# A change to a kernel

A Trainium2 kernel in raw Bass. Each change is traced through the code before it is run; then its result is given, and at the end why.

## The inputs

From the reference program:

~~~python
kernel_name = 'mk_decoder_preln_d1_seqx_r8_1df686'
~~~

The reference program's inputs, by name, type and shape:

~~~text
x: float32 [8, 128, 512]
ctx_4096: float32 [8, 128, 512]
L0_attn_Wq: float32 [512, 512]
L0_attn_Wk: float32 [128, 512]
L0_attn_Wv: float32 [128, 512]
L0_attn_Wo: float32 [512, 512]
L0_xattn_Wq: float32 [512, 4096]
L0_xattn_Wk: float32 [512, 1024]
L0_xattn_Wv: float32 [512, 1024]
L0_xattn_Wo: float32 [4096, 512]
L0_xattn_q_norm_w: float32 [128]
L0_xattn_k_norm_w: float32 [128]
L0_ffn_weight_q4: int32 [8192, 16]
L0_ffn_weight_scale: float32 [8192, 1]
L0_ffn_bias: float32 [512]
~~~

## The kernel

This version passes the check below. Parts that the changes do not touch are left out, as marked.

~~~python
from contextlib import ExitStack
import concourse.bass as bass
from concourse import mybir
ALU = mybir.AluOpType
ACT = mybir.ActivationFunctionType
AX = mybir.AxisListType
F32 = mybir.dt.float32
F32R = mybir.dt.float32r
BF16 = mybir.dt.bfloat16
I32 = mybir.dt.int32
P = 128
B, S, D = 8, 128, 512
C = D // P
H, KVH, HD = 32, 8, 16
G = H // KVH
HALF = HD // 2
XKVH, XG, XD = 8, 4, 128
KV = 2 * S
LN_EPS, RMS_EPS = 1e-5, 1e-6
NEG = -3.3895313892515355e38
WARM_UP = 32
def wait(eng, sem, count):
    if not (isinstance(count, int) and count <= 0):
        eng.wait_ge(sem, count)
# ... lines 25 to 36 left out
def split_matmuls(pe, out, parts, start=True, stop=True):
    terms = [(a, b) for lh, ll, rh, rl in parts for a, b in ((lh, rh), (lh, rl), (ll, rh))]
    for i, (lhsT, rhs) in enumerate(terms):
        mm = pe.matmul(out, lhsT, rhs, start=start and i == 0, stop=stop and i == len(terms) - 1)
    return mm
def high_parts_first(pe, out, parts, low, count, start=True, stop=True):
# ... lines 43 to 46 left out
    for i, (_, ll, rh, _) in enumerate(parts):
        mm = pe.matmul(out, ll, rh, start=False, stop=stop and i == len(parts) - 1)
    return mm
def self_attention(nc, mem, io):
    E = S // 2
# ... lines 52 to 54 left out
    HALVES = (slice(0, H // 2), slice(H // 2, H))
    with ExitStack() as ctx:
        def sb(name, shape, dt=F32):
            return ctx.enter_context(nc.sbuf_tensor(name, shape, dt))
        def ps(name, shape=(P, 512)):
            return ctx.enter_context(nc.psum_tensor(name, list(shape), F32))
        def signals(names):
            return [ctx.enter_context(nc.semaphore(name)) for name in names.split()]
        norm_w = sb("norm_w", [P, 2])
        ctx_raw = sb("ctx_raw", [P, 512])
        raw_qo, raw_kv, wq, wkv = mem["raw_wq"], mem["raw_wkv"], mem["wq"], mem["wkv"]
        wo = [sb(f"a_wo_{x}", [P, G, D], F32R) for x in ("hi", "lo")]
        cos = sb("cos", [P, 2, HD])
        sin = sb("sin", [P, 2, HD])
# ... lines 69 to 77 left out
        xnT = [sb(f"a_xnT_{x}", [P, C, S], F32R) for x in ("hi", "lo")]
        xn2 = sb("a_xn2", [P, D])
        rot_c = sb("rot_c", [P, H + KVH, HD])
        rot_s = sb("rot_s", [P, H + KVH, HD])
        rot = sb("rot", [P, H + KVH, HD])
        q_stack = sb("q_stack", [P, H, 4, HD], F32R)
        k_stack = sb("k_stack", [P, KVH, 2, 2, HD], F32R)
        qT = sb("a_qT", [P, 4, 2, 2, S], F32R)
        kT = [sb(f"a_kT{i}", [P, KVH // 2, 2, S], F32R) for i in range(2)]
        v_pad = [sb(f"a_v_pad{i}", [P, 2 * (P + HD)]) for i in range(2)]
        v_low = [sb(f"a_v_low{i}", [P, 2 * (P + HD)]) for i in range(2)]
        neg_max = sb("a_neg_max", [P, 2, 2 * G])
        total = sb("a_total", [P, H])
        inv = sb("a_inv", [P, H])
        p = sb("a_p", [P, 2, 512])
        pT = sb("a_pT", [P, UNITS, 512])
        inv_wide = sb("a_inv_wide", [P, G, KVH, HD])
        invT = sb("a_invT", [P, G, S])
        o = invT
        oT = [sb(f"a_oT_{x}", [P, G, S], F32R) for x in ("hi", "lo")]
        acc, xT, cT, ident, minus_half = mem["x"], mem["xT"], mem["cT"], mem["ident"], mem["minus_half"]
        ps_s = [mem["ps_kv"], mem["ps_q"]]
        ps_pT = [ps(f"a_ps_pT{i}") for i in range(2)]
        ps_o = ps("a_ps_o")
        ps_t = ps("a_ps_t")
        ps_u = ps("a_ps_u")
        ps_w = ps("a_ps_w")
        x0_in, x1_in, x_in, wkv_in, tab_in, wo_in, ctx_in, *wq_in = signals("x0_in x1_in x_in awkv_in tab_in awo_in ctx_in awq0_in awq1_in")
        (xnT_ps, q_ps, kv_ps, qTu_ps, qTt_ps, kT_ps, s_ps, pT_ps, pv_ps, invT_ps, y_ps, x2T_ps) = signals(
            "xnT_ps q_ps kv_ps qTu_ps qTt_ps kT_ps s_ps pT_ps pv_ps invT_ps y_ps x2T_ps")
        exp_done, xn_hi, q_hi, qT_sb, kT1_sb, invT_sb, o_hi, x2_hi = signals("exp_done xn_hi q_hi qT_sb kT1_sb invT_sb o_hi x2_hi")
        (stats_ok, moments_ok, xn_ok, w_hi, w_lo, wo_hi, wo_lo, xn_lo, max_ok, q_roped, k_roped, v_ok, q_lo) = signals(
            "stats_ok moments_ok xn_ok aw_hi aw_lo awo_hi awo_lo xn_lo max_ok q_roped k_roped v_ok q_lo")
        (pT_sb, kT0_sb, inv_ok, wide_ok, o_ok, o_lo, acc_ok, stats2_ok, moments2_ok, xn2_ok, x2_lo) = signals(
            "pT_sb kT0_sb inv_ok wide_ok o_ok o_lo acc_ok stats2_ok moments2_ok xn2_ok x2_lo")
        (zeroed, consts, var_eps, rstd_ok, var2_eps, rstd2_ok, q_rot, k_rot, k_hi, k_lo, ctx_hi, ctx_lo) = signals(
            "zeroed consts var_eps rstd_ok var2_eps rstd2_ok q_rot k_rot k_hi k_lo ctx_hi ctx_lo")
# ... lines 115 to 120 stand in the diff
                return [G * (4 * c + 2 * r + h) + 2 * m for c in range(2) for m in range(2) for r in range(2)]
            return [G * (4 * (TILE[k] % 2) + 2 * r + h) + 2 * m + 1 for m in range(2) for r in range(2)]
        def halves_apart(tile, at):
            return tile[:].rearrange("p (m u a q) -> p m a u q", m=2, u=2, a=2)[:, at // 2, at % 2]
        @block.sync
        def _(sp):
            sp.dma_start(acc[:, 0, :], io["x"][0]).then_inc(x0_in, 16)
            for c in (0, 2):
                sp.dma_start(raw_qo[:, c:c + 2, :], io["a_wq"][:, c:c + 2, :]).then_inc(wq_in[c // 2], 16)
            sp.dma_start(raw_kv[:], io["a_wkv"]).then_inc(wkv_in, 16)
            sp.dma_start(acc[:, 1, :], io["x"][1]).then_inc(x1_in, 16)
            sp.dma_start(cos[:], io["cos"]).then_inc(tab_in, 16)
            sp.dma_start(sin[:], io["sin"]).then_inc(tab_in, 16)
            sp.dma_start(acc[:, 2:B, :], io["x"][2:B].rearrange("b s d -> s b d")).then_inc(x_in, 16)
            sp.wait_ge(w_lo, 2)
            sp.dma_start(raw_qo[:], io["a_wo"]).then_inc(wo_in, 16)
            for n in range(B):
                wait(sp, ctx_lo, n)
                sp.dma_start(ctx_raw[:], io["ctxT"][n]).then_inc(ctx_in, 16)
                if n == B - 3:
# ... lines 141 to 147 left out
        def _(pool):
            pool.memset(minus_half[:], -0.5).then_inc(zeroed, 1)
            pool.memset(ident[:], 0.0).then_inc(zeroed, 1)
            pool.wait_ge(zeroed, 2)
            pool.affine_select(out=ident[:], in_=ident[:], compare_op=ALU.not_equal, fill=1.0, base=0,
                               pattern=[[-1, P]], channel_multiplier=1).then_inc(ident_ok, 1)
            def rstd_1(i, rows):
                pool.wait_ge(moments_ok, i + 1)
                pool.tensor_scalar(rstd[:, rows], moments[:, rows, 1], LN_EPS, None, ALU.add).then_inc(var_eps, 1)
                pool.wait_ge(var_eps, i + 1)
                pool.tensor_tensor(rstd[:, rows], rstd[:, rows], minus_half[:, rows], ALU.pow).then_inc(rstd_ok, 1)
# ... lines 159 to 173 left out
            pool.tensor_copy(ident16[:], ident[:]).then_inc(consts, 1)
# ... lines 175 to 177 left out
            def rotate_queries(m, half=None):
                rows = slice(0, H) if m else HALVES[half]
                pool.wait_ge(q_roped, m + 2 if m else half + 1)
                if m:
                    pool.wait_ge(q_lo, m + 1)
                pool.tensor_tensor(rot[:, rows, :], rot_c[:, rows, :], rot_s[:, rows, :], ALU.add).then_inc(q_rot, 1)
            def rotate_keys(m):
                pool.wait_ge(k_roped, m + 1)
                wait(pool, kT_ps, m)
                pool.tensor_tensor(rot[:, H:, :], rot_c[:, H:, :], rot_s[:, H:, :], ALU.add).then_inc(k_rot, 1)
                c, s, keys = (t[:, H:, :].unsqueeze(2).broadcast_to([P, KVH, 2, HD]) for t in (rot_c, rot_s, rot))
# ... lines 189 to 203 left out
            def cross_weights_low(i):
                w, raw = ((wkv, raw_kv), (wq, raw_qo))[i]
# ... lines 206 to 227 left out
        def _(act):
            def xn_high(m):
                act.wait_ge(xnT_ps, m + 1)
                act.activation(xnT[0][:], ps_t[:], ACT.Copy).then_inc(xn_hi, 1)
            def queries_high(m, half=None):
                rows = slice(0, H) if m else HALVES[half]
                act.wait_ge(q_rot, m + 2 if m else half + 1)
                wait(act, qTu_ps, 2 * m)
                wait(act, qTt_ps, 2 * m)
                act.activation(q_stack[:, rows, 0:2, :], rot[:, rows, :].unsqueeze(2).broadcast_to([P, rows.stop - rows.start, 2, HD]),
                               ACT.Copy).then_inc(q_hi, 1)
            def query_tiles(m, i):
                act.wait_ge((qTu_ps, qTt_ps)[i % 2], 2 * m + i // 2 + 1)
                act.activation(qT[:, i], (ps_t if i % 2 else ps_u)[:], ACT.Copy).then_inc(qT_sb, 1)
            def key_tiles(m):
                act.wait_ge(kT_ps, m + 1)
                act.activation(kT[m % 2][E:P, :, 1, :], ps_w[E:P, :].rearrange("p (h s) -> p h s", s=S), ACT.Copy).then_inc(kT1_sb, 1)
            def exps(n, k):
# ... lines 246 to 250 left out
                for t, at in enumerate(total_columns(k)):
                    e = act.activation(p[:, k % 2, t * width:(t + 1) * width], ps_s[k % 2][:, t * width:(t + 1) * width], ACT.Exp,
                                       bias=neg_max[:, k % 2, t:t + 1], accum_out=total[:, at:at + 1])
                e.then_inc(exp_done, 1)
            def inverse_transposed(n):
                act.wait_ge(invT_ps, n + 1)
                wait(act, o_lo, n)
                act.activation(invT[:], ps_u[:], ACT.Copy).then_inc(invT_sb, 1)
            def output_high(n):
                act.wait_ge(o_ok, n + 1)
                act.activation(oT[0][:], o[:], ACT.Copy).then_inc(o_hi, 1)
            def x2_high(n):
                act.wait_ge(x2T_ps, n + 1)
                act.activation(xT[0][:, :, n * S:(n + 1) * S], ps_t[:].rearrange("p (c s) -> p c s", c=C),
                               ACT.Copy).then_inc(x2_hi, 1)
            def query_weights_high(c):
                half = slice(2 * c, 2 * c + 2)
                act.wait_ge(wq_in[c], 16)
                act.activation(wq[0][:, half, :], raw_qo[:, half, :], ACT.Copy).then_inc(w_hi, 1)
            query_weights_high(0)
            xn_high(0)
            query_weights_high(1)
            act.wait_ge(wkv_in, 16)
            act.activation(wkv[0][:], raw_kv[:], ACT.Copy).then_inc(wkv_hi, 1)
# ... lines 275 to 289 stand in the diff
                    key_tiles(0)
                if after:
                    query_tiles(n + 1, 0)
                if after and now:
                    key_tiles(n + 1)
                if now:
                    exps(n, 5)
                if after:
                    query_tiles(n + 1, 1)
                if n == -1:
                    act.wait_ge(wo_in, 16)
                    act.activation(wo[0][:], raw_qo[:], ACT.Copy).then_inc(wo_hi, 1)
                if after:
                    query_tiles(n + 1, 2)
                if n >= 1:
                    x2_high(n - 1)
                if now:
                    inverse_transposed(n)
                if after:
                    exps(n + 1, 0)
                if now:
# ... lines 311 to 315 left out
        @block.vector
        def _(dve):
            def normalised(m):
                dve.wait_ge(rstd_ok, (1, 2, 3, 3, 4, 4, 4, 4)[m])
                wait(dve, xnT_ps, m)
                dve.tensor_scalar(xn[:], acc[:, m, :], moments[:, m, 0:1], rstd[:, m:m + 1],
                                  ALU.subtract, ALU.mult).then_inc(xn_ok, 1)
            def xn_low(m):
                dve.wait_ge(xn_hi, m + 1)
                dve.tensor_tensor(xnT[1][:], ps_t[:].rearrange("p (c s) -> p c s", c=C), f32(xnT[0][:]),
                                  ALU.subtract).then_inc(xn_lo, 1)
            def rope(source, lo, hi, which, done):
                rows = source.rearrange("p (h d) -> p h d", d=HD)
                def table(t, a, b):
                    return t[:, which, a:b].unsqueeze(1).broadcast_to([P, hi - lo, b - a])
                dve.tensor_tensor(rot_c[:, lo:hi, :], rows, table(cos, 0, HD), ALU.mult)
                dve.tensor_tensor(rot_s[:, lo:hi, 0:HALF], rows[:, :, HALF:], table(sin, 0, HALF), ALU.mult)
                dve.tensor_tensor(rot_s[:, lo:hi, HALF:], rows[:, :, 0:HALF], table(sin, HALF, HD),
                                  ALU.mult).then_inc(done, 1)
            def rope_queries(m, half=None):
                dve.wait_ge(q_ps, m + 1)
# ... lines 337 to 352 stand in the diff
                    spread = v_low[m % 2][E * r:E * r + E].rearrange("p (h w) -> p h w", h=2)[:, :, 0:P].rearrange(
                        "p h (c r w) -> p h c r w", c=2, r=2)
                    i = dve.tensor_copy(spread[:, :, :, r, 0:HD], rows[0:E, :, :, r, :])
                i.then_inc(v_ok, 1)
            def queries_low(m, half=None):
                rows = slice(0, H) if m else HALVES[half]
                dve.wait_ge(q_hi, m + 2 if m else half + 1)
                dve.tensor_tensor(q_stack[:, rows, 2:4, :], rot[:, rows, :].unsqueeze(2).broadcast_to([P, rows.stop - rows.start, 2, HD]),
                                  f32(q_stack[:, rows, 0:2, :]), ALU.subtract).then_inc(q_lo, 1)
            def key_tiles(m):
                dve.wait_ge(kT_ps, m + 1)
                dve.wait_ge(kT1_sb, m + 1)
                dve.tensor_copy(kT[m % 2][0:E, :, 0, :], ps_w[0:E, :].rearrange("p (h s) -> p h s", s=S)).then_inc(kT0_sb, 1)
            def maxima(n, k):
                dve.wait_ge(s_ps, UNITS * n + k + 1)
                blocks = 8 if k in LOWER else 4
                dve.tensor_reduce(neg_max[:, k % 2, 0:blocks], ps_s[k % 2][:].rearrange("p (t s) -> p t s", t=blocks),
                                  AX.X, ALU.max, negate=True).then_inc(max_ok, 1)
            def probs_transposed(n, k):
                dve.wait_ge(pT_ps, UNITS * n + k + 1)
                wait(dve, pv_ps, 2 * n - 1 + k // UNITS_PER_HALF)
                dve.tensor_copy(pT[:, k], ps_pT[k % 2][:]).then_inc(pT_sb, 1)
            def inverse_totals(n):
# ... lines 376 to 379 left out
                dve.tensor_copy(inv_wide[:], inv[:].rearrange("p (j x) -> p x j", x=G).unsqueeze(3)
                                .broadcast_to([P, G, KVH, HD])).then_inc(wide_ok, 1)
            def output(n):
                dve.wait_ge(invT_sb, n + 1)
                dve.wait_ge(pv_ps, 2 * (n + 1))
                dve.tensor_tensor(o[:], ps_o[:].rearrange("p (g s) -> p g s", g=G), invT[:], ALU.mult).then_inc(o_ok, 1)
# ... lines 386 to 388 left out
            def residual(n):
                dve.wait_ge(y_ps, n + 1)
                dve.tensor_tensor(acc[:, n, :], ps_w[:], acc[:, n, :], ALU.add).then_inc(acc_ok, 1)
# ... lines 392 to 404 left out
            def cross_weights_high(i):
                w, raw = ((wkv, raw_kv), (wq, raw_qo))[i]
                dve.wait_ge(xw_in, 32)
                dve.wait_ge((kv_ps, q_ps)[i], B)
                dve.tensor_copy(w[0][:], raw[:]).then_inc(xw_hi, 1)
            def statistics(rows):
                for b in rows:
                    dve.bn_stats(stats[:, b, :], acc[:, b, :]).then_inc(stats_ok, 1)
                dve.wait_ge(stats_ok, rows[-1] + 1)
                for b in rows:
                    i = dve.bn_aggr(moments[:, b, :], stats[:, b, :])
                i.then_inc(moments_ok, 1)
            def query_weights_low(c):
                half = slice(2 * c, 2 * c + 2)
                dve.wait_ge(w_hi, c + 1)
                dve.tensor_tensor(wq[1][:, half, :], raw_qo[:, half, :], f32(wq[0][:, half, :]), ALU.subtract).then_inc(w_lo, 1)
            dve.wait_ge(x0_in, 16)
            statistics(range(1))
            normalised(0)
            query_weights_low(0)
            xn_low(0)
            query_weights_low(1)
            dve.wait_ge(wkv_hi, 1)
            dve.tensor_tensor(wkv[1][:], raw_kv[:], f32(wkv[0][:]), ALU.subtract).then_inc(wkv_lo, 1)
            dve.wait_ge(x1_in, 16)
            statistics(range(1, 2))
            normalised(1)
            dve.wait_ge(tab_in, 32)
            for n in range(-1, B + 1):
                now, after, later = 0 <= n < B, n + 1 < B, n + 2 < B
# ... lines 435 to 443 stand in the diff
                    maxima(n, 3)
                    probs_transposed(n, 0)
                    probs_transposed(n, 1)
                if later and n >= 0:
                    normalised(n + 2)
                if n >= 1:
                    residual(n - 1)
                if now:
                    maxima(n, 4)
                if after and now:
# ... lines 454 to 460 stand in the diff
                    statistics(range(2, 4))
                    queries_low(0, 1)
                if n == 0:
                    statistics(range(4, B))
                if after:
                    key_tiles(n + 1)
                if now:
                    maxima(n, 5)
                if n >= 1:
                    statistics_2(n - 1)
                if now:
                    probs_transposed(n, 3)
                    probs_transposed(n, 4)
                if n >= 1:
                    normalised_2(n - 1)
                if now:
                    inverse_totals(n)
# ... lines 478 to 488 stand in the diff
                    x2_low(n - 1)
                if now:
# ... lines 491 to 497 stand in the diff
                    dve.tensor_tensor(wo[1][:], raw_qo[:], f32(wo[0][:]), ALU.subtract).then_inc(wo_lo, 1)
                if now:
                    output_low(n)
                if after:
                    maxima(n + 1, 2)
                if n == B - 2:
                    cross_weights_high(1)
            dve.wait_ge(norm_in, 32)
            dve.scalar_tensor_tensor(mem["key_scale"][:], norm_w[:, 0:1], float(XD) ** -0.5, norm_w[:, 1:2],
                                     ALU.mult, ALU.mult).then_inc(scale_ok, 1)
        @block.tensor
        def _(pe):
            ident_halves = ident[:].rearrange("p (u q) -> p u q", u=2)
            def xn_transposed(m):
                pe.wait_ge(xn_ok, m + 1)
                wait(pe, xn_lo, m)
                wait(pe, qT_sb, 4 * m - 4)
# ... lines 515 to 520 stand in the diff
                wait(pe, qT_sb, 4 * m - 1)
                wait(pe, invT_sb, m - 1)
                split_matmuls(pe, ps_u[:], [(xnT[0][:, c, :], xnT[1][:, c, :], wq[0][:, c, :], wq[1][:, c, :])
                                            for c in range(C)]).then_inc(q_ps, 1)
# ... lines 525 to 533 stand in the diff
                pe.wait_ge(q_lo, m + 2 if m or i > 1 else 1)
                if i == 1:
                    wait(pe, qT_sb, 4 * m)
                    if m + 1 < B:
                        pe.wait_ge(xn_lo, m + 2)
                if i == 2:
                    pe.wait_ge(qT_sb, 4 * m + 1)
                if i == 3:
                    pe.wait_ge(qT_sb, 4 * m + 2)
                    wait(pe, x2_lo, m - 1)
                tile = ps_t if i % 2 else ps_u
                for h in range(4):
                    pair = q_stack[:, 8 * i + 2 * h:8 * i + 2 * h + 2].rearrange("p h a d -> p (h a d)")
                    mm = pe.transpose(halves_apart(tile, h), f32(pair), ident_halves)
                mm.then_inc((qTu_ps, qTt_ps)[i % 2], 1)
            def key_tiles(m):
                pe.wait_ge(k_lo, m + 1)
                pe.wait_ge(v_ok, m + 1)
                wait(pe, acc_ok, m - 1)
                for h in range(4):
                    pair = k_stack[:, 2 * h:2 * h + 2].rearrange("p r b a d -> p (r b a d)")
                    mm = pe.transpose(ps_w[:, h * S:(h + 1) * S], f32(pair), ident[:])
                mm.then_inc(kT_ps, 1)
            def scores(n, k):
                pe.wait_ge(qT_sb, 4 * n + (1, 2, 2, 3, 4, 4)[k])
                pe.wait_ge(kT0_sb, n + 1)
                pe.wait_ge(kT1_sb, n + 1)
                wait(pe, exp_done, UNITS * n + k - 1)
                tile, keys = ps_s[k % 2], kT[n % 2]
                if k in LOWER:
                    h = k // UNITS_PER_HALF
                    for c in range(2):
                        for m in range(2):
                            at = (2 * c + m) * S
                            pe.matmul(tile[:, at:at + S].rearrange("p (r s) -> p r s", r=2), qT[:, 2 * h + c, m, 0],
                                      keys[:, 2 * h + c, :, 0:E], start=at == 0, stop=False)
                    mm = pe.matmul(tile[:], ident16[:], mask[:].rearrange("p t s -> p (t s)"), start=False, stop=True)
                else:
                    for m in range(2):
                        pe.matmul(tile[:, 2 * m * S:(2 * m + 2) * S], qT[:, TILE[k], m, 1],
                                  keys[:, TILE[k]].rearrange("p r s -> p (r s)"), start=m == 0, stop=False)
                    mm = pe.matmul(tile[:].rearrange("p (t s) -> p t s", t=4)[:, :, E:], ident16[:], mask[:, 0:4, :],
                                   start=False, stop=True)
                mm.then_inc(s_ps, 1)
# ... lines 578 to 583 stand in the diff
                mm.then_inc(pT_ps, 1)
            def values(n, h):
                pe.wait_ge(pT_sb, UNITS * n + UNITS_PER_HALF * (h + 1))
# ... lines 587 to 592 stand in the diff
                        at = P * h + 32 * t
                        moving = pT[:, UNITS_PER_HALF * h + t // 2, 256 * (t % 2):256 * (t % 2 + 1)]
                        mm = pe.matmul(outs[32 * t:32 * t + 32, 1], v_pad[n % 2][:, at:at + 32],
                                       moving.rearrange("p (g s) -> p g s", g=G), start=False, stop=False, tile_position=(0, 32 * t))
                    return mm
                def lower_rows():
                    for c in range(2):
                        at = P * h + 64 * c
                        moving = pT[:, LOWER[h], 256 * c:256 * (c + 1)]
                        mm = pe.matmul(outs[64 * c:64 * c + 64, 0], v_low[n % 2][:, at:at + 64],
                                       moving.rearrange("p (g s) -> p g s", g=G), start=h == 0, stop=h == 1, tile_position=(0, 64 * c))
                    return mm
                if h == 0:
                    lower_rows()
                    mm = upper_rows()
                else:
                    upper_rows()
                    mm = lower_rows()
                mm.then_inc(pv_ps, 1)
            def inverse_transposed(n):
                pe.wait_ge(wide_ok, n + 1)
# ... lines 614 to 616 left out
                for x in range(G):
                    m, u = x // 2, x % 2
                    out = ps_u[:].rearrange("p (m a u q) -> p m u a q", m=2, a=2, u=2)[:, m, u]
                    mm = pe.transpose(out, inv_wide[:, x].rearrange("p j d -> p (j d)"), ident_halves)
                mm.then_inc(invT_ps, 1)
            def project_output(n):
                pe.wait_ge(wo_lo, 1)
                pe.wait_ge(o_lo, n + 1)
                if n + 2 < B:
                    pe.wait_ge(v_ok, n + 3)
                else:
                    pe.wait_ge(kT0_sb, B)
                    pe.wait_ge(kT1_sb, B)
                    pe.wait_ge(acc_ok, n)
                split_matmuls(pe, ps_w[:], [(oT[0][:, g, :], oT[1][:, g, :], wo[0][:, g, :], wo[1][:, g, :])
                                            for g in range(G)]).then_inc(y_ps, 1)
            def xn2_transposed(n):
                pe.wait_ge(xn2_ok, n + 1)
                if n + 2 < B:
                    pe.wait_ge(qT_sb, 4 * n + 10)
                else:
                    pe.wait_ge(qT_sb, 4 * B)
                    pe.wait_ge(x2_lo, n)
                for c in range(C):
                    mm = pe.transpose(ps_t[:, c * S:(c + 1) * S], xn2[:, c * P:(c + 1) * P], ident[:])
                mm.then_inc(x2T_ps, 1)
            pe.wait_ge(ident_ok, 1)
            for i in range(WARM_UP):
                pe.transpose(ps_w[:, 0:P], ident[:], ident[:])
            xn_transposed(0)
            for i in range(WARM_UP // 4):
                pe.transpose(ps_w[:, 0:P], ident[:], ident[:])
            pe.wait_ge(xn_hi, 1)
            pe.wait_ge(xn_lo, 1)
            for half in range(2):
                pe.wait_ge(w_lo, half + 1)
                mm = split_matmuls(pe, ps_u[:], [(xnT[0][:, c, :], xnT[1][:, c, :], wq[0][:, c, :], wq[1][:, c, :])
                                                 for c in (2 * half, 2 * half + 1)], start=half == 0, stop=half == 1)
            mm.then_inc(q_ps, 1)
# ... lines 656 to 663 stand in the diff
                if n >= 1:
                    project_output(n - 1)
                if now:
                    scores(n, 4)
                if later and n >= 0:
                    xn_transposed(n + 2)
                if now:
                    probs_transposed(n, 2)
                if after:
                    key_tiles(n + 1)
                if now:
                    scores(n, 5)
                    probs_transposed(n, 3)
                if after:
# ... lines 678 to 688 stand in the diff
                    query_tiles(n + 1, 2)
                if now:
                    probs_transposed(n, 4)
# ... lines 692 to 698 stand in the diff
                if n >= 1:
                    xn2_transposed(n - 1)
                if after and now:
                    scores(n + 1, 1)
# ... lines 703 to 709 stand in the diff
                    query_tiles(n + 1, 3)
                    probs_transposed(n + 1, 0)
                    probs_transposed(n + 1, 1)
                    scores(n + 1, 3)
            pe.wait_ge(exp_done, UNITS * B)
            pe.wait_ge(ctx_lo, B)
            pe.wait_ge(xw_lo, 2)
            for t, src in enumerate((cT, xT)):
                rows = [s[:].rearrange("p (c s) -> p c s", c=C) if s is cT[i] else s for i, s in enumerate(src)]
                mm = split_matmuls(pe, mem["ps_kv"][:, t * 2 * XD:(t + 1) * 2 * XD],
                                   [(rows[0][:, c, 0:S], rows[1][:, c, 0:S], wkv[0][:, c, :], wkv[1][:, c, :])
                                    for c in range(C)])
            mm.then_inc(mem["kv_ps"], 1)
            project_output(B - 1)
            split_matmuls(pe, mem["ps_q"][:], [(xT[0][:, c, 0:S], xT[1][:, c, 0:S], wq[0][:, c, :], wq[1][:, c, :])
                                               for c in range(C)]).then_inc(mem["q_ps"], 1)
            xn2_transposed(B - 1)
def cross_attention_and_linear(nc, mem, io):
    with ExitStack() as ctx:
        def sb(name, shape, dt=F32):
            return ctx.enter_context(nc.sbuf_tensor(name, shape, dt))
        def split(name, shape):
            return [sb(f"{name}_{x}", shape, F32R) for x in ("hi", "lo")]
        def ps(name):
            return ctx.enter_context(nc.psum_tensor(name, [P, 512], F32))
        def signals(names):
            return [ctx.enter_context(nc.semaphore(name)) for name in names.split()]
        NKV, STEPS, R = 2 * XD, XKVH * B, 32
        LAST = XKVH - 1
        raw_wq, raw_wkv, raw_wo = mem["raw_wq"], mem["raw_wkv"], sb("raw_wo", [P, XG, D])
        wq = [mem["wq"], split("wq1", [P, C, D])]
# ... lines 741 to 763 left out
        w = wq[0]
        f_bias = sb("f_bias", [P, D])
        stats, moments, rstd = sb("f_stats", [P, B, 6]), sb("f_moments", [P, B, 2]), sb("f_rstd", [P, B])
        xnT = [[wkv[0][x][:, :, i * S:(i + 1) * S] for x in range(2)] for i in range(2)]
        base, y = (raw_wq[:, 2 * i:2 * i + 2, :] for i in range(2))
        acc, xT, cT, ident, minus_half = mem["x"], mem["xT"], mem["cT"], mem["ident"], mem["minus_half"]
        cT = [t[:].rearrange("p (c s) -> p c s", c=C) for t in cT]
        ps_s = [ps(f"ps_s{i}") for i in range(2)]
        ps_q, ps_kv = mem["ps_q"], mem["ps_kv"]
        ps_o, ps_y = ps("ps_o"), ps("ps_y")
# ... lines 774 to 777 left out
        kv_ps, q_ps = mem["kv_ps"], mem["q_ps"]
# ... lines 779 to 870 left out
        def _(pool):
            def weights_low(w, raw, rows, hi, lo, count):
                pool.wait_ge(hi, count)
                for c in rows:
# ... lines 875 to 927 left out
            for s in range(STEPS):
# ... lines 929 to 935 left out
                if j < LAST and b in (3, 4):
                    weights_low(wq[(j + 1) % 2], raw_wq, (2 * b - 6, 2 * b - 5), wq_hi, wq_lo, j + 1)
# ... lines 938 to 958 left out
        def _(act):
# ... lines 960 to 962 left out
            def exps(s, h):
                act.wait_ge(bias_ok, 2 * s + h + 1)
                for g in range(2 * h, 2 * h + 2):
                    scores = ps_s[g // 2][:, g % 2 * KV:(g % 2 + 1) * KV]
                    e = act.activation(scores, scores, ACT.Exp, bias=bias[:, g:g + 1],
# ... lines 968 to 992 left out
            def output_high(s):
                act.wait_ge(o_ps, s + 1)
                act.activation(oT[0][:].rearrange("p g (i c) -> p g i c", i=4),
                               ps_o[:].rearrange("p (i g c) -> p g i c", i=4, g=XG), ACT.Copy).then_inc(o_hi, 1)
# ... lines 997 to 999 left out
            def xn_high(b):
                act.wait_ge(xnT_ps, b + 1)
                if b >= 2:
                    act.wait_ge(f_ps, b - 1)
                act.activation(xnT[b % 2][0], ps_xn[:].rearrange("p (c s) -> p c s", c=C), ACT.Copy).then_inc(xn_hi, 1)
# ... lines 1005 to 1011 left out
            for s in range(STEPS):
# ... lines 1013 to 1018 left out
                if j < LAST and b == 3:
                    weights_high(wq[(j + 1) % 2], raw_wq, wq_in, j + 1, wq_hi)
# ... lines 1021 to 1030 left out
                if j == LAST:
                    if b in (2, 4):
                        linear_high(b // 2 - 1)
                    if b >= 4:
                        xn_high(b - 4)
# ... lines 1036 to 1042 left out
            xn_high(4)
            probs_high(STEPS - 1)
            output_high(STEPS - 1)
            xn_high(5)
            xn_high(6)
            xn_high(7)
        @block.vector
        def _(dve):
            def biases(s):
                dve.wait_ge(q_rms_ok, s + 1)
                for h in range(2):
                    two = slice(2 * h, 2 * h + 2)
                    dve.wait_ge(s_ps, 2 * s + h + 1)
                    dve.tensor_reduce(neg_max[:, two], ps_s[h][:].rearrange("p (g k) -> p g k", g=2), AX.X, ALU.max,
# ... lines 1057 to 1061 left out
            def probs(s, h):
# ... lines 1063 to 1066 left out
                dve.tensor_tensor(p[:, two, :], ps_s[h][:].rearrange("p (g k) -> p g k", g=2),
# ... lines 1068 to 1082 left out
            def queries_blocked(s):
                dve.wait_ge(q_ps, s + 1)
# ... lines 1085 to 1096 left out
            def output_low(s):
                dve.wait_ge(o_hi, s + 1)
                dve.tensor_tensor(oT[1][:].rearrange("p g (i c) -> p g i c", i=4),
                                  ps_o[:].rearrange("p (i g c) -> p g i c", i=4, g=XG),
# ... lines 1101 to 1130 left out
            def xn_low_row(b):
                dve.wait_ge(xn_hi, b + 1)
                dve.tensor_tensor(xnT[b % 2][1], ps_xn[:].rearrange("p (c s) -> p c s", c=C), f32(xnT[b % 2][0]),
# ... lines 1134 to 1199 left out
        def _(pe):
            def project_keys_values(s):
                j, b = divmod(s, B)
                wait(pe, v_lo, s)
                wait(pe, k_ok, s)
                wait(pe, wkv_lo, 2 * j)
                rows, weight = slice(b * S, (b + 1) * S), wkv[j % 2]
                for t, src in enumerate((cT, xT)):
                    mm = split_matmuls(pe, ps_kv[:, t * NKV:(t + 1) * NKV],
                                       [(src[0][:, c, rows], src[1][:, c, rows], weight[0][:, c, :], weight[1][:, c, :])
                                        for c in range(C)])
                mm.then_inc(kv_ps, 1)
            def project_queries(s):
# ... lines 1213 to 1216 left out
                rows, weight = slice(b * S, (b + 1) * S), wq[j % 2]
                split_matmuls(pe, ps_q[:], [(xT[0][:, c, rows], xT[1][:, c, rows], weight[0][:, c, :], weight[1][:, c, :])
                                            for c in range(C)]).then_inc(q_ps, 1)
            def scores(s):
                pe.wait_ge(qT_lo, s + 1)
                pe.wait_ge(kT_lo, s + 1)
                wait(pe, p_ok, 2 * s)
                for g in range(XG):
                    mm = split_matmuls(pe, ps_s[g // 2][:, g % 2 * KV:(g % 2 + 1) * KV],
                                       [(qT[0][:, g, :], qT[1][:, g, :], kT[0][:], kT[1][:])])
                    if g % 2:
                        mm.then_inc(s_ps, 1)
            def values(s):
# ... lines 1230 to 1232 left out
                split_matmuls(pe, ps_o[:], [(v[s % 5][0][:, t, :], v[s % 5][1][:, t, :], hi[:, :, t, :], lo[:, :, t, :])
                                            for t in range(2)]).then_inc(o_ps, 1)
            def project_output(s):
# ... lines 1236 to 1239 left out
                split_matmuls(pe, ps_y[:], [(oT[0][:, g, :], oT[1][:, g, :], wo[0][:, g, :], wo[1][:, g, :])
                                            for g in range(XG)]).then_inc(y_ps, 1)
            def last_values():
# ... lines 1243 to 1246 left out
                for t in range(2):
                    for x in range(2):
                        pe.matmul(ps_o[:], v[s % 5][x][:, t, :], hi[:, :, t, :], start=t == 0 and x == 0, stop=False)
                pe.wait_ge(pT_lo, s + 1)
                for t in range(2):
                    mm = pe.matmul(ps_o[:], v[s % 5][0][:, t, :], lo[:, :, t, :], start=False, stop=t == 1)
                mm.then_inc(o_ps, 1)
# ... lines 1254 to 1258 left out
            def last_linear():
                pe.wait_ge(xn_hi, B)
                pe.wait_ge(out_ok, B - 2)
                x = xnT[(B - 1) % 2]
                high_parts_first(pe, ps_f[(B - 1) % 2][:], [(x[0][:, c, :], x[1][:, c, :], w[0][:, c, :], w[1][:, c, :])
                                                            for c in range(C)], xn_lo, B).then_inc(f_ps, 1)
            def xn_transposed(b):
                pe.wait_ge(xn_ok, b + 1)
                wait(pe, xn_lo, b)
                for c in range(C):
                    start = 2 * P * (c % 2) + c // 2
                    mm = pe.transpose(ps_xn[:, c * S:(c + 1) * S], xn[:, b % 2, start:start + 2 * P - 1:2], ident[:])
                mm.then_inc(xnT_ps, 1)
            def linear(b):
# ... lines 1273 to 1278 left out
                x = xnT[b % 2]
                for h in range(2):
                    if b == 0:
                        pe.wait_ge(w_lo, h + 1)
                    mm = split_matmuls(pe, ps_f[b % 2][:], [(x[0][:, c, :], x[1][:, c, :], w[0][:, c, :], w[1][:, c, :])
                                                            for c in (2 * h, 2 * h + 1)], start=h == 0, stop=h == 1)
                mm.then_inc(f_ps, 1)
            for s in (1, 2):
                project_keys_values(s)
                project_queries(s)
            for s in range(STEPS):
                j, b = divmod(s, B)
                scores(s)
                if s >= 2:
                    values(s - 2)
                if s + 3 < STEPS:
                    project_keys_values(s + 3)
# ... lines 1296 to 1316 left out
def build(nc, io):
    with ExitStack() as ctx:
        def sb(name, shape, dt=F32):
            return ctx.enter_context(nc.sbuf_tensor(name, shape, dt))
        mem = {
# ... lines 1322 to 1324 left out
            "ident": sb("ident", [P, P]),
# ... lines 1326 to 1329 left out
            "wq": [sb(f"wq_{h}", [P, C, D], F32R) for h in ("hi", "lo")],
            "wkv": [sb(f"wkv_{h}", [P, C, 2 * XD], F32R) for h in ("hi", "lo")],
            "ps_q": ctx.enter_context(nc.psum_tensor("ps_q", [P, 512], F32)),
            "ps_kv": ctx.enter_context(nc.psum_tensor("ps_kv", [P, 512], F32)),
            "q_ps": ctx.enter_context(nc.semaphore("b_q_ps")),
            "kv_ps": ctx.enter_context(nc.semaphore("b_kv_ps")),
# ... lines 1336 to 1338 left out
def kernel(**inputs):
# ... lines 1340 to 1343 left out
    inv_freq = (1.0 / np.float32(10000.0) ** (np.arange(0, HD, 2, dtype=np.float32) / np.float32(HD))).astype(np.float32)
# ... lines 1345 to 1347 left out
    key_scale = np.float32(1 / np.sqrt(HD))
    laid = {
        "x": a["x"],
        "ctxT": a["ctx_4096"].reshape(B * S, C, P).transpose(1, 2, 0).reshape(C, P, 2, 512).transpose(0, 2, 1, 3).reshape(2 * C, P, 512),
        "a_wq": a["L0_attn_Wq"].T.reshape(C, P, 2, 4, G, HD).transpose(1, 0, 3, 4, 2, 5).reshape(P, C, D),
        "a_wkv": np.concatenate([a[w].T.reshape(C, P, 2, 4, HD).transpose(1, 0, 3, 2, 4).reshape(P, C, KVH * HD)
                                 for w in ("L0_attn_Wk", "L0_attn_Wv")], 2),
        "a_wo": a["L0_attn_Wo"].T.reshape(2, 2, 2, G, HD, D).transpose(2, 0, 1, 4, 3, 5).reshape(P, G, D),
# ... lines 1356 to 1378 left out
~~~

## The check

Each version is built for the chip and then run in the instruction-level simulator with its race detector on. The run must end, and the outputs must be finite and agree with the reference within bounds. A version can fail by a data race, a semaphore race, a deadlock, NaN or inf, wrong values, a read of memory that it has not written, or a refusal by the build. The simulator fills memory that was never written with NaN and refuses most reads of bytes that still belong to an earlier tile.

## Change 1, to the kernel above

~~~diff
--- before.py
+++ after.py
@@ -115,6 +115,8 @@
         wkv_hi, wkv_lo, ident_ok, triangle = signals("awkv_hi awkv_lo ident_ok triangle")
         xw_in, xw_hi, xw_lo, norm_in, scale_ok = signals("xw_in xw_hi xw_lo norm_in scale_ok")
         block = ctx.enter_context(nc.Block())
+        def kv_bank(m):
+            return ps_pT[1] if m == 1 else ps_w
         def total_columns(k):
             h = k // UNITS_PER_HALF
             if k in LOWER:
@@ -275,15 +277,15 @@
             for n in range(-1, B + 1):
                 now, after = 0 <= n < B, n + 1 < B
                 if n == -1:
+                    xn_high(1)
                     queries_high(0, 0)
+                    queries_high(0, 1)
                 elif after:
                     queries_high(n + 1)
                 if now:
                     exps(n, 3)
-                if n + 2 < B:
+                if now and n + 2 < B:
                     xn_high(n + 2)
-                if n == -1:
-                    queries_high(0, 1)
                 if now:
                     exps(n, 4)
                 if n == -1:
@@ -337,16 +339,17 @@
                 if m:
                     dve.wait_ge(q_rot, m + 1)
                 rows = slice(0, H) if m else HALVES[half]
-                rope(ps_u[:, rows.start * HD:rows.stop * HD], rows.start, rows.stop, 0, q_roped)
+                source = ps_o if m == 1 else ps_u
+                rope(source[:, rows.start * HD:rows.stop * HD], rows.start, rows.stop, 0, q_roped)
             def rope_keys(m):
                 dve.wait_ge(kv_ps, m + 1)
                 wait(dve, k_hi, m)
-                rope(ps_w[:, 0:KVH * HD], H, H + KVH, 1, k_roped)
+                rope(kv_bank(m)[:, 0:KVH * HD], H, H + KVH, 1, k_roped)
             def pad_values(m):
                 if m < 2:
                     dve.wait_ge(zeroed, 9)
                 wait(dve, pv_ps, 2 * m - 2)
-                rows = ps_w[:, KVH * HD:2 * KVH * HD].rearrange("p (h c r d) -> p h c r d", h=2, c=2, r=2)
+                rows = kv_bank(m)[:, KVH * HD:2 * KVH * HD].rearrange("p (h c r d) -> p h c r d", h=2, c=2, r=2)
                 spread = v_pad[m % 2][:].rearrange("p (h w) -> p h w", h=2)[:, :, 0:P].rearrange("p h (t w) -> p h t w", t=4)
                 dve.tensor_copy(spread[:, :, :, 0:HD], rows.rearrange("p h c r d -> p h (c r) d"))
                 for r in range(2):
@@ -435,9 +438,10 @@
                 if n == -1:
                     rope_queries(0, 0)
                     rope_keys(0)
-                    rope_queries(0, 1)
+                    xn_low(1)
                     pad_values(0)
                     queries_low(0, 0)
+                    rope_queries(0, 1)
                 elif after:
                     rope_queries(n + 1)
                 if now:
@@ -454,7 +458,7 @@
                     queries_low(n + 1)
                 if now:
                     probs_transposed(n, 2)
-                if later:
+                if later and now:
                     xn_low(n + 2)
                 if n == -1:
                     dve.wait_ge(x_in, 16)
@@ -478,11 +482,12 @@
                     probs_transposed(n, 5)
                 if n == B - 2:
                     cross_weights_high(0)
+                if later:
+                    rope_keys(n + 2)
                 if n == -1:
+                    pad_values(1)
                     maxima(0, 0)
                     maxima(0, 1)
-                if later:
-                    rope_keys(n + 2)
                 if after and now:
                     maxima(n + 1, 0)
                 if n >= 1:
@@ -491,7 +496,7 @@
                     output(n)
                 if after and now:
                     maxima(n + 1, 1)
-                if later:
+                if later and now:
                     pad_values(n + 2)
                 if n == -1:
                     dve.wait_ge(wo_hi, 1)
@@ -515,6 +520,11 @@
                 for c in range(C):
                     mm = pe.transpose(ps_t[:, c * S:(c + 1) * S], xn[:, c * P:(c + 1) * P], ident[:])
                 mm.then_inc(xnT_ps, 1)
+            def second_row_queries(half):
+                mm = split_matmuls(pe, ps_o[:], [(xnT[0][:, c, :], xnT[1][:, c, :], wq[0][:, c, :], wq[1][:, c, :])
+                                                 for c in (2 * half, 2 * half + 1)], start=half == 0, stop=half == 1)
+                if half:
+                    mm.then_inc(q_ps, 1)
             def project_queries(m):
                 pe.wait_ge(xn_hi, m + 1)
                 pe.wait_ge(xn_lo, m + 1)
@@ -525,9 +535,10 @@
             def project_keys_values(m):
                 pe.wait_ge(xn_hi, m + 1)
                 pe.wait_ge(xn_lo, m + 1)
-                wait(pe, kT0_sb, m)
-                wait(pe, kT1_sb, m)
-                split_matmuls(pe, ps_w[:, 0:2 * KVH * HD],
+                if m != 1:
+                    wait(pe, kT0_sb, m)
+                    wait(pe, kT1_sb, m)
+                split_matmuls(pe, kv_bank(m)[:, 0:2 * KVH * HD],
                               [(xnT[0][:, c, :], xnT[1][:, c, :], wkv[0][:, c, :], wkv[1][:, c, :])
                                for c in range(C)]).then_inc(kv_ps, 1)
             def query_tiles(m, i):
@@ -578,6 +589,8 @@
             def probs_transposed(n, k):
                 pe.wait_ge(exp_done, UNITS * n + k + 1)
                 wait(pe, pT_sb, UNITS * n + k - 1)
+                if n == 0 and k == 1:
+                    pe.wait_ge(v_ok, 2)
                 for t in range(4):
                     at = t if k in LOWER else 2 * (t % 2) + t // 2
                     mm = pe.transpose(ps_pT[k % 2][:, at * S:(at + 1) * S], p[:, k % 2, t * S:(t + 1) * S], ident[:])
@@ -587,6 +600,8 @@
                 if h == 0:
                     pe.wait_ge(v_ok, n + 1)
                     wait(pe, o_ok, n)
+                    if n == 0:
+                        pe.wait_ge(q_roped, 3)
                 outs = ps_o[:].rearrange("p (g u s) -> p u g s", g=G, u=2)
                 def upper_rows():
                     for t in range(4):
@@ -656,8 +671,9 @@
             pe.wait_ge(wkv_lo, 1)
             project_keys_values(0)
             xn_transposed(1)
-            for i in range(3 * WARM_UP // 4):
+            for i in range(WARM_UP // 4):
                 pe.transpose(ps_pT[0][:, 0:P], ident[:], ident[:])
+            project_keys_values(1)
             pe.wait_ge(consts, 2)
             for n in range(-1, B):
                 now, after, later = 0 <= n < B, n + 1 < B, n + 2 < B
@@ -678,11 +694,11 @@
                     query_tiles(n + 1, 0)
                 if n == -1:
                     query_tiles(0, 1)
-                    for i in range(WARM_UP // 4):
-                        pe.transpose(ps_pT[0][:, 0:P], ident[:], ident[:])
+                    second_row_queries(0)
                     scores(0, 0)
+                    scores(0, 1)
+                    second_row_queries(1)
                     query_tiles(0, 2)
-                    scores(0, 1)
                 if now:
                     values(n, 0)
                 if after and now:
@@ -692,7 +708,7 @@
                 if after and now:
                     query_tiles(n + 1, 1)
                     scores(n + 1, 0)
-                if later:
+                if later and now:
                     project_keys_values(n + 2)
                 if now:
                     probs_transposed(n, 5)
@@ -703,7 +719,7 @@
                 if now:
                     inverse_transposed(n)
                     values(n, 1)
-                if later:
+                if later and now:
                     project_queries(n + 2)
                 if after:
                     scores(n + 1, 2)
~~~

### Trace

1. Hunks, in order.
- `kv_bank(m)`: row 1 maps to `ps_pT[1]`, other rows to `ps_w`.
- ACT, n = -1: `xn_high(1)` goes first, then `queries_high(0, 0)` and `queries_high(0, 1)`. The later `xn_high` is limited to n >= 0.
- DVE `rope_queries`: row 1 reads `ps_o`. `rope_keys` and `pad_values` read `kv_bank(m)`.
- DVE, n = -1: the order becomes `rope_queries(0, 0)`, `rope_keys(0)`, `xn_low(1)`, `pad_values(0)`, `queries_low(0, 0)`, `rope_queries(0, 1)`. The later `xn_low` is limited to n >= 0.
- DVE: `rope_keys(1)` and `pad_values(1)` precede `maxima(0, 0)`.
- PE: `second_row_queries` writes `ps_o` and increments `q_ps`. `project_keys_values(1)` drops the kT waits, writes `ps_pT[1]` and moves before the loop.
- PE: new waits `v_ok` 2 in `probs_transposed(0, 1)` and `q_roped` 3 in `values(0, 0)`.
- PE, n = -1: warm-up transposes are cut, `scores(0, 1)` precedes `query_tiles(0, 2)`, and `project_queries(1)` is gone.

2. Does the early `project_keys_values(1)` hang? It waits for `xn_hi` 2 and `xn_lo` 2. PE has already issued `xn_transposed(1)`, whose waits are `xn_ok` 2 (`normalised(1)`, before the DVE loop) and `xn_lo` 1. ACT reaches `xn_high(1)` right after its weight copies and needs only `xnT_ps` 2. DVE reaches `xn_low(1)` after `rope_queries(0, 0)` (`q_ps` 1) and `rope_keys(0)` (`kv_ps` 1), both from earlier PE work. No cycle.

3. Are row 0's `xnT` reads over before `xn_high(1)` overwrites it? `project_keys_values(0)` precedes `xn_transposed(1)` on PE, and `xn_high(1)` waits for that transpose. The Trainium skill's TensorE page says matmuls start and complete in program order, so the reads are over. Closed.

4. `ps_pT[1]`. Its first writer is `project_keys_values(1)`; the warm-up uses `ps_pT[0]`. Its readers are `rope_keys(1)` (waits `kv_ps` 2) and then `pad_values(1)`, whose last copy raises `v_ok` to 2. The next writer is `probs_transposed(0, 1)`, which has `pe.wait_ge(v_ok, 2)`. The columns are 0:128 for keys and 128:256 for values, and the projection writes 0:256. Closed.

5. Removed kT waits: does `key_tiles(1)` overwrite `ps_w` too early? It waits for `v_ok` 2. On DVE `key_tiles(0)` precedes `pad_values(1)` and itself waits for `kT1_sb` 1. `scores(0, 0)` on PE also waits for `kT0_sb` 1 and `kT1_sb` 1. Row 2's projection comes after `key_tiles(1)` and waits for both at 2. Closed.

6. `ps_o`. `second_row_queries(0)` has start at the first term and `(1)` has stop at the last, both in one bank; `scores` between them write `ps_s`, another bank. The operands were waited for by `project_keys_values(1)` and by `w_lo` 2. `q_ps` goes 1 to 2 there, and `rope_queries(1)` waits for `q_ps` 2. `q_roped` counts 1, 2 for the halves and 3 for row 1, so `values(0, 0)` waiting for 3 follows the read. Closed.

7. Removed `project_queries(1)` had carried `wait(pe, qT_sb, 3)`, protecting `ps_u` after `query_tiles(0, 2)`. The next writer of `ps_u` is `query_tiles(1, 0)` at n = 0. Before it, `scores(0, 3)` waits for `qT_sb` 3 and `scores(0, 4)` for 4. Closed.

8. DVE at the end of n = -1: `rope_keys(1)` waits for `kv_ps` 2 (early) and `k_hi` 1; `pad_values(1)` waits for `zeroed` 9. `maxima(0, 0)` waits for `s_ps` 1. PE's path to `scores(0, 0)` needs q_lo 1, `kT0_sb` 1 and `qT_sb` 1, all upstream. `query_tiles(0, 2)` needs q_lo 2, which `queries_low(0, 1)` gives earlier on DVE. `scores(0, 1)` needs `qT_sb` 2, from tiles already issued. No cycle.

9. `ps_u` in row 0, after the reorder of `rope_queries(0, 1)`. PE writes all 512 query columns of row 0 there. DVE reads columns 0:256 in `rope_queries(0, 0)` and 256:512 in `rope_queries(0, 1)`. The next PE writer is `query_tiles(0, 0)`, with `tile = ps_t if i % 2 else ps_u`. Its four `halves_apart(tile, h)` outputs cover the four (m, a) pairs with both u blocks, so together they cover the whole bank.
Its wait is `pe.wait_ge(q_lo, m + 2 if m or i > 1 else 1)`, that is `q_lo` 1; the other branches are for i = 1, 2, 3. `q_lo` 1 comes from `queries_low(0, 0)`. Before the change `rope_queries(0, 1)` preceded `queries_low(0, 0)` on DVE, so `q_lo` 1 covered both reads. Now the second read follows the increment. Does something else order it?

10. Other waits ahead of `query_tiles(0, 0)` on PE, after those of `project_keys_values(1)` (`xn_hi` 2 and `xn_lo` 2, both before the second read): `consts` 2, then `key_tiles(0)` with `k_lo` 1 and `v_ok` 1. `v_ok` 1 is from `pad_values(0)`, before the second read too. `q_hi` 1, behind `q_lo` 1, needs only `q_rot` 1, hence `q_roped` 1. `queries_high(0, 1)` follows on ACT, but nothing before `query_tiles(0, 0)` waits for it.
What is left is `k_lo` 1. `rotate_keys(0)` waits for `k_roped` 1, raised before `rope_queries(0, 1)`. It would cover the second read if Pool ran `rotate_queries(0, 1)`, which waits for `q_roped` 2, ahead of the instruction that raises `k_lo`. Pool's call order is left out. No printed wait gives that order, and DVE issues `rope_keys(0)` before `rope_queries(0, 1)`, as it did before the change.

11. Consequence on the printed lines: once `queries_low(0, 0)` completes, PE may transpose into `ps_u` while DVE runs the three multiplies of `rope_queries(0, 1)` out of the same bank and partitions. The Trainium skill's PSUM page says a TensorE write against a VectorE read on one bank and quadrant is an error, and that the hardware does not arbitrate. It is also a plain overwrite before read of columns 256:512.

12. Remaining: `rope_queries(1)` writes `rot_c` and `rot_s` after `q_rot` 2, unchanged. `xn_transposed(2)` into `ps_t` comes after PE's own work on row 1 and keeps its waits. These hold.

13. Forecast: the new banks for row 1 are guarded, and no hang appears. The fault found is row 0's `ps_u`: moving `rope_queries(0, 1)` behind the `v_ok` and `q_lo` increments leaves no printed order between that read and `query_tiles(0, 0)`. The hidden Pool order is the one thing that could still close it. A data race is the likely first failure; wrong values would rank behind it.

Verdict before the run: it fails with a data race (chance of passing: 27 in 100).

### Result

The version failed with a data race.

~~~text
PsumBankConflict: PSUM bank conflict (core 0): PE WRITE(a_ps_u) and the earlier DVE READ(a_ps_u) both use PSUM bank 6, partitions 0-31, and nothing orders them: the earlier instruction is DVE instruction #24 and engine PE is only synchronized with DVE instructions through #21.
Prior Instruction I-875 : DVE TensorTensor out=[dt.float32@rot_s_set+264:[[640, 128], [16, 16], [1, 8]]] in=[dt.float32@a_ps_u_set+256:[[512, 128], [16, 16], [1, 8]], dt.float32@sin_set+8:[[32, 128], [0, 16], [1, 8]]] op=AluOpType.mult  update:S[q_roped]++1
Current Instruction I-1577 :  PE Matmult wait:S[q_lo]>=1 out=[dt.float32@a_ps_u_set:[[512, 128], [128, 2], [1, 64]]] in=[dt.float32@ident_set:[[128, 128], [1, 128]], dt.float32@q_stack_set:[[2048, 128], [1, 128]]] start_tensor_calc=True stop_tensor_calc=True is_transpose=True tile_size=(128, 128) tile_position=(0, 0) 
~~~

## Trying a fix

Step 9 found this. DVE #24 is the last multiply of `rope_queries(0, 1)`; #21 is `queries_low(0, 0)`, whose `q_lo` 1 is all that the transpose I-1577 of `query_tiles(0, 0)` awaits. PE needs `q_roped` 2 there, which keeps the new DVE order.

~~~diff
--- before.py
+++ after.py
@@ -544,4 +544,6 @@
             def query_tiles(m, i):
                 pe.wait_ge(q_lo, m + 2 if m or i > 1 else 1)
+                if m == 0 and i == 0:
+                    pe.wait_ge(q_roped, 2)
                 if i == 1:
                     wait(pe, qT_sb, 4 * m)
~~~

`q_roped` reaches 2 on the very multiply that the message names, so every read of row 0's `ps_u` precedes the transposes. That multiply needs only `q_ps` 1 and earlier DVE work, so no cycle arises. The third increment comes later on DVE, in `rope_queries(1)`, and cannot disturb the count. The remaining risk is a second fault, hidden so far, in the left-out Pool order or the new uses of `ps_o` and `ps_pT[1]`; their printed guards look complete. Chance of passing: 85 in 100.

The patched version passed the check.

The run confirms that `q_roped` 2 before `query_tiles(0, 0)` closes the reported fault and that the added wait does not deadlock; the patched version was not run on a chip. The patch cures the fault. It gives up the overlap of the first query tile with the second half's rope. Putting `rope_queries(0, 1)` back before `queries_low(0, 0)` would also order the read, but takes back part of the change.

## Why change 1 failed

In the first passing kernel `rope_queries(0, 1)` stood before `queries_low(0, 0)`, so `q_lo` 1 covered both reads of `ps_u`.

The deciding rule is the checker's bank rule in the message. The Trainium skill's PSUM page agrees: a TensorE write against a VectorE read on one bank and quadrant is an error, even at disjoint columns, so a chip is exposed when they overlap (not run).

The trace in hindsight. The forecast was right. Steps 9 to 11 decided it, and they hold. Step 12 is loose: on PE `xn_transposed(2)` follows row 1's projections but precedes `key_tiles(1)` and row 1's query tiles, so its kept waits, `xn_lo` 2 and `qT_sb` 4, are what guard `ps_t`. Step 10 rested on Pool's call order, which is left out, so `k_lo` 1 stayed a doubt. The message settles it: `k_lo` does not cover the second read. Step 9's whole-bank count holds over four transposes; the reported one writes columns 0:64 and 128:192, which miss the read, but the report is a bank conflict all the same, and later transposes overwrite 256:512. The trace named no second fault, and the patched version passed with none.

To carry over. When a PSUM read moves past an instruction whose semaphore lets TensorE rewrite that bank, recheck whether that semaphore's count, or another wait ahead of the write, still follows the read, by bank and quadrant and not by column.
